# A change to a kernel

A Trainium2 kernel in raw Bass. Each change is traced through the code before it is run; then its result is given, and at the end why.

## The inputs

From the reference program:

~~~python
kernel_name = 'mk_seq_postln_d2_jaxref_r8_347a53'
~~~

The reference program's inputs, by name, type and shape:

~~~text
L0_attn_x: float32 [16, 256, 128]
L0_attn_ln1_g: float32 [128]
L0_attn_ln1_b: float32 [128]
L0_attn_w_qkv: float32 [128, 384]
L0_attn_b_qkv: float32 [384]
L0_attn_w_out: float32 [128, 128]
L0_attn_b_out: float32 [128]
L0_attn_ln2_g: float32 [128]
L0_attn_ln2_b: float32 [128]
L0_attn_w1: float32 [128, 512]
L0_attn_b1: float32 [512]
L0_attn_w2: float32 [512, 128]
L0_attn_b2: float32 [128]
L0_ffn_gate_weight: float32 [8, 128]
L0_ffn_w1: float32 [8, 512, 128]
L0_ffn_b1: float32 [8, 512]
L0_ffn_w2: float32 [8, 128, 512]
L0_ffn_b2: float32 [8, 128]
L1_attn_Wq: float32 [128, 128]
L1_attn_Wk: float32 [128, 128]
L1_attn_Wv: float32 [128, 128]
L1_attn_Wo: float32 [128, 128]
L1_attn_bo: float32 [128]
L1_ffn_gate_w: float32 [128, 8]
L1_ffn_w1: float32 [8, 128, 512]
L1_ffn_b1: float32 [8, 512]
L1_ffn_w2: float32 [8, 512, 128]
L1_ffn_b2: float32 [8, 128]
~~~

## The kernel

This version passes the check below. Parts that the changes do not touch are left out, as marked.

~~~python
import concourse.bass as bass
from concourse import mybir
from contextlib import ExitStack
P = 128
NB, TB, C = 16, 256, 128
T = NB * TB
NT = T // P
H, HD = 16, 8
BK = 64
E, F = 8, 512
FB = F // P
CT = 512
NC_ = T // CT
EPS = 1e-5
# ... lines 15 to 37 left out
class Tally:
    def __init__(self, eng, sem, per, b):
        self.eng, self.sem, self.per, self.b, self.n = eng, sem, per, b, 0
    def inc(self, ins):
        ins.then_inc(self.sem, 1)
        self.n += 1
    def wait(self):
        self.eng.wait_ge(self.sem, self.b * self.per + self.n)
    def link(self, ins):
        self.inc(ins)
        self.wait()
class Turn:
    def __init__(self, i, off):
        self.n, self.p, self.half = i * 2 + off, off % 2, i + off // 2
        self.first = isinstance(i, int) and i * 2 + off < 1
        self.early = isinstance(i, int) and i * 2 + off < 2
def wait(eng, sem, value):
    if isinstance(value, int) and value <= 0:
        return
    eng.wait_ge(sem, value)
def settle(eng, passed):
    eng.sem_inc(passed, 1)
# ... lines 60 to 67 left out
    def sb(self, name, shape, dt=F32):
        return self.ctx.enter_context(self.nc.sbuf_tensor(f"{self.tag}__{name}", shape, dt))
    def ps(self, name, shape, dt=F32):
        return self.ctx.enter_context(self.nc.psum_tensor(f"{self.tag}__{name}", shape, dt))
    def sem(self, name):
        self.sems.append(self.nc.alloc_semaphore(f"{self.tag}__{name}"))
        return self.sems[-1]
# ... lines 75 to 90 left out
def unpacked(m, name):
    dt, parts = PACKS[name]
    whole = m.sb(name, [P, sum(numbers(shape) for _, shape in parts)], dt)
    at, views = 0, {}
    for part, shape in parts:
        v = whole[:, at:at + numbers(shape)]
        at += numbers(shape)
        if len(shape) == 2:
            v = v.rearrange("p (a b) -> p a b", a=shape[0])
        if len(shape) == 3:
            v = v.rearrange("p (a b c) -> p a b c", a=shape[0], b=shape[1])
        views[part] = v
    return whole, views
# ... lines 104 to 122 left out
def attention_0(nc, d, keep, rows):
    with ExitStack() as ctx:
        m = Mem(nc, ctx, "a")
        (a32, f32), (a16, f16), (abf, bf16) = (unpacked(m, n) for n in ("a32", "a16", "abf"))
# ... lines 127 to 129 left out
        ident, ident16, identb, causal = keep["ident"], f16["ident16"], bf16["identb"], bf16["causal"]
        bo = m.sb("bo", [P, P])
# ... lines 132 to 136 left out
        mv = m.sb("mv", [P, 2, 2])
        half = m.sb("half", [P, 2])
        rstd = m.sb("rstd", [P, 2])
        hn = m.sb("hn", [P, 2, C])
# ... lines 141 to 143 left out
        low = m.sb("low", [P, 2, TB], F16)
# ... lines 145 to 155 left out
        S = m.ps("S", [P, 2, 512])
# ... lines 157 to 159 left out
        WA = m.ps("WA", [P, 512])
        WB = m.ps("WB", [P, 512])
        MT = MI[:, 0:256].bitcast(F16).rearrange("p (a b) -> p a b", a=4)
        loaded = m.sem("loaded")
        cleared = m.sem("cleared")
# ... lines 165 to 167 left out
        var_done = m.sem("var_done")
        rstd_done = m.sem("rstd_done")
        pool_ln = m.sem("pool_ln")
        passed_pool, passed_dve = m.sem("passed_pool"), m.sem("passed_dve")
        hn_done = m.sem("hn_done")
        lift_full, lift_free = m.sem("lift_full"), m.sem("lift_free")
        qk_full, low_done = m.sem("qk_full"), m.sem("low_done")
        proj_full, proj_free = m.sem("proj_full"), m.sem("proj_free")
        vproj_full, va_done = m.sem("vproj_full"), m.sem("va_done")
        out_full = m.sem("out_full")
        high_done = m.sem("high_done")
# ... lines 179 to 186 left out
        causal_done = m.sem("causal_done")
        pv_done = m.sem("pv_done")
        ot_free = m.sem("ot_free")
# ... lines 190 to 196 stand in the diff
        scale = float(HD) ** -0.5
        block = ctx.enter_context(nc.Block())
# ... lines 199 to 211 stand in the diff
                    sp.wait_ge(hn_done, i // 5 + 1)
                sp.dma_start(blanks[:, i], blank[:]).then_inc(blanked, 16)
# ... lines 214 to 220 stand in the diff
            pool.memset(mpad[:], 0.0).then_inc(cleared, 1)
            pool.wait_ge(cleared, 1)
            for v in va:
                pool.memset(v[:, :, :, HD:HD + 1], 1.0).then_inc(cleared, 1)
            pool.wait_ge(cleared, 4)
# ... lines 226 to 237 stand in the diff
                        ins = pool.tensor_tensor(keep["xs"][:, 2 * n + a, :], x[:, 2 * n + a, :], bo[:], ALU.add)
                    ins.then_inc(xb_done, 1)
                if what == "weights":
                    for u in (2 * k, 2 * k + 1):
                        pool.wait_ge(exp_done, n * 8 + u + 1)
                        settle(pool, passed_pool)
                        v = pt[:, u % 4, :].rearrange("p (a i) -> p a i", a=8)
                        pool.affine_select(out=v, in_=v, compare_op=ALU.is_ge, fill=0.0, base=BK,
                                           pattern=[[0, 8], [1, BK]],
                                           channel_multiplier=-1).then_inc(causal_done, 1)
# ... lines 248 to 256 stand in the diff
                        ins = act.activation(hT[:, BK:BK + TB], WA[:, 0:TB], ACT.Identity, scale=g1, bias=s1)
                    if n >= 4:
                        ins = act.activation(aT[:], WA[:, TB:2 * TB], ACT.Copy)
                    ins.then_inc(lift_free, 1)
                if what == "qk":
# ... lines 262 to 265 left out
                    ins.then_inc(high_done, 1)
                if what == "proj":
                    act.wait_ge(proj_full, n * 4 + k + 1)
# ... lines 269 to 277 left out
                if what == "weights":
                    for u in (2 * k, 2 * k + 1):
                        act.wait_ge(st_full, n * 8 + u + 1)
                        wait(act, pv_done, n * 8 + u - 3)
                        act.activation(pt[:, u % 4, :], ST[:, u % 2, :], ACT.Exp, scale=scale).then_inc(exp_done, 1)
                if what == "copy":
                    act.wait_ge(pv_done, n * 8 + 4 * k + 4)
                    wait(act, back_full, n * 2 - 1 + k)
                    act.activation(ots[:, k, :], OT[:], ACT.Copy).then_inc(ot_free, 1)
# ... lines 287 to 295 stand in the diff
                    t = Tally(dve, ln, 3, n)
                    for a in range(2):
                        t.inc(dve.bn_stats(st[:, a, :], x[:, 2 * n + a, :]))
                    t.wait()
                    settle(dve, passed_dve)
                    t.inc(dve.bn_aggr(mv[:, 0, :], st[:, 0, :]))
                    dve.bn_aggr(mv[:, 1, :], st[:, 1, :]).then_inc(var_done, 1)
                if what == "norm":
                    wait(dve, lift_full, n)
                    dve.wait_ge(rstd_done, n + 1)
                    dve.tensor_scalar(hn[:, 0, :], x[:, 2 * n, :], mv[:, 0, 0:1], rstd[:, 0:1],
                                      ALU.subtract, ALU.mult)
                    dve.tensor_scalar(hn[:, 1, :], x[:, 2 * n + 1, :], mv[:, 1, 0:1], rstd[:, 1:2],
                                      ALU.subtract, ALU.mult).then_inc(hn_done, 1)
                if what == "low":
                    dve.wait_ge(high_done, n + 1)
                    for a in range(2):
                        ins = dve.scalar_tensor_tensor(out=low[:, a, :], in0=WA[:, a * TB:(a + 1) * TB],
# ... lines 314 to 327 left out
                if what == "mpad":
                    dve.wait_ge(s_free, n * 8 + 4 * k + 4)
                    wait(dve, mt_full, n * 2 - 1 + k)
                    t = Tally(dve, mx_own, 2, n)
# ... lines 332 to 340 left out
                if what == "back":
                    o4 = MI[:].rearrange("p (g a e) -> p g a e", g=4, e=32)
                    dve.wait_ge(back_full, n * 2 + k + 1)
                    t = Tally(dve, norm_own, 2, n)
# ... lines 345 to 347 left out
                    ins = dve.tensor_tensor(ob[n % 2][:, k, :].rearrange("p (a g e) -> p g a e", a=4, g=4),
                                            o4[:, :, :, 0:HD], rc4[:, :, :, None].to_broadcast([P, 4, 4, HD]),
                                            ALU.mult)
                    ins.then_inc(back_free, 1)
                if what == "output":
                    dve.wait_ge(out_full, n + 1)
                    dve.wait_ge(xb_done, n + 1)
                    t = Tally(dve, x1_own, 1, n)
                    x1, xs = keep["x1"][:, 2 * n:2 * n + 2, :], keep["xs"][:, 2 * n:2 * n + 2, :]
                    t.inc(dve.tensor_tensor(x1, WB[:, 0:TB].rearrange("p (t c) -> p t c", t=2), xs, ALU.add))
                    t.wait()
                    dve.tensor_tensor(xs, x1, x[:, 2 * n:2 * n + 2, :], ALU.add).then_inc(x1_done, 1)
# ... lines 360 to 367 stand in the diff
            def step(what, n, k):
                if what == "lift":
                    wait(pe, lift_free, n)
                    wait(pe, proj_free, min(n * 4 - 1, NB * 4))
                    if n < NB:
                        pe.wait_ge(hn_done, n + 1)
                        for a in range(2):
                            ins = pe.transpose(WA[:, a * P:(a + 1) * P], hn[:, a, :], ident[:])
                    if n >= 4:
                        pe.wait_ge(back_free, n * 2 - 6)
                        for a in range(2):
                            ins = pe.transpose(WA[:, TB + a * P:TB + (a + 1) * P], ob[n % 2][:, a, :], ident[:])
                    ins.then_inc(lift_full, 1)
                if what == "qk":
                    pe.wait_ge(lift_free, n + 1)
                    pe.matmul(WA[:, 0:TB], wq[:], hT[:, BK:BK + TB], start=True, stop=True)
# ... lines 384 to 389 stand in the diff
                        wait(pe, x1_done, n - 3)
                    wait(pe, proj_free, n * 4 + k - 1 if k > 1 else 0)
                    for a in range(2):
                        dst, g, w = (WA, WB)[k % 2][:, a * TB:(a + 1) * TB], 2 * (k % 2) + a, k // 2
                        pe.matmul(dst, spread[:, 2 * w, g, :], high[:, w, :], start=True, stop=False)
                        ins = pe.matmul(dst, spread[:, 2 * w + 1, g, :], low[:, w, :], start=False, stop=True)
                    ins.then_inc(proj_full, 1)
# ... lines 397 to 449 left out
                if what == "back":
                    pe.wait_ge(ot_free, n * 2 + k + 1)
                    mi_taken(min(n * 2 + 3 + k, 2 * NB), n * 2 + k)
                    for a in range(4):
                        ins = pe.transpose(MI[:, a * P:(a + 1) * P], ots[:, k, a * P:(a + 1) * P], ident[:])
                    ins.then_inc(back_full, 1)
                if what == "output":
                    pe.wait_ge(lift_free, n + 5)
# ... lines 458 to 464 left out
M_JOBS = NC_
PAIRS_0 = NC_ * E
JOBS = M_JOBS + PAIRS_0
# ... lines 468 to 474 stand in the diff
    return ("m", s, 0) if s < M_JOBS else ("e", (s - M_JOBS) // E, (s - M_JOBS) % E)
def is_pair(s):
    return M_JOBS <= s < JOBS
# ... lines 478 to 491 left out
def places_0():
    order = [j for _, j in folds_0()]
    chunk = lambda j: job(j)[1]
    place = {j: k for k, j in enumerate(order)}
    opens = {j for k, j in enumerate(order) if all(chunk(i) != chunk(j) for i in order[:k])}
    closes = {j: s for k, (s, j) in enumerate(folds_0()) if all(chunk(i) != chunk(j) for i in order[k + 1:])}
    ended = {s + 1: chunk(j) for j, s in closes.items()}
    return place, opens, set(closes), ended
def uses_0(ended):
# ... lines 501 to 512 left out
            left.append(("sum", s - COUNT_0))
        if s == COUNT_0 + ROUNDS + 2:
            left.append(("gates", 0))
    return {u: k for k, u in enumerate(left)}, {u: k for k, u in enumerate(right)}
# ... lines 517 to 528 stand in the diff
        accm = m.sb("accm", [P, 2, CT])
        acc = m.sb("acc", [P, NC_, CT])
        tmp = m.sb("tmp", [P, CT])
        b2s = m.sb("b2s", [P, E])
        half = m.sb("half", [P, 4])
# ... lines 534 to 537 left out
        mv = m.sb("mv", [P, 4, 2])
        rstd = m.sb("rstd", [P, 4])
        r = m.sb("r", [P, 4, C])
# ... lines 541 to 547 stand in the diff
        Ls = m.sb("Ls", [P, N])
        below = m.sb("below", [P, 3, N])
        ones = m.sb("ones", [P, P])
# ... lines 551 to 558 left out
        add = m.sb("add", [P, 1], U32)
        kth = m.sb("kth", [P, 1])
        gt = m.sb("gt", [P, N])
        gT = m.sb("gT", [P, 2, P])
        HB = m.ps("HB", [P, 4, CT])
# ... lines 564 to 576 stand in the diff
        left, right = uses_0(ended)
        order = [j for _, j in folds_0()]
        xa, xs, x1, ident = keep["xa"], keep["xs"], keep["x1"], keep["ident"]
        def toks(c):
            return slice(c * CT, (c + 1) * CT)
        def tiles(c):
            return slice(4 * c, 4 * c + 4)
        def weights_of(s):
            kind, _, e = job(s)
# ... lines 586 to 596 stand in the diff
            eng.wait_ge(s_["qb_full"], right[use] + 1)
# ... lines 598 to 609 stand in the diff
            sp.wait_ge(s_["sent"], 16)
            for k, j in enumerate(order):
                _, c, e = job(j)
                wait(sp, s_["g_used"], k - G_RING + 1)
                sp.dma_start(G[:, k % G_RING], gates[e:e + 1, toks(c)].to_broadcast([P, CT])
                             ).then_inc(s_["g_in%d" % (k % G_RING)], 16)
        @block.gpsimd
        def _(pool):
            pool.memset(half[:], -0.5).then_inc(s_["half_set"], 1)
            pool.wait_ge(s_["half_set"], 1)
            done = 0
            for s in range(BEGIN, END):
                c = s + 2
                if 0 <= c < M_JOBS:
                    pool.wait_ge(s_["xh0_done"], c + 1)
                    pool.tensor_tensor(xl[:, toks(c)], h2[:], xh[:, toks(c)], ALU.subtract).then_inc(s_["xl0_done"], 1)
                if 0 <= s - 1 < M_JOBS or s in ended:
                    pool.wait_ge(s_["var_done"], done + 1)
                    settle(pool, s_["passed_pool"])
                    t = Tally(pool, s_["pool1"], 1, done)
                    t.link(pool.tensor_scalar(rstd[:], mv[:, :, 1], EPS, 1.0, ALU.add, ALU.mult))
                    pool.tensor_tensor(rstd[:], rstd[:], half[:], ALU.pow).then_inc(s_["rstd_done"], 1)
                    done += 1
                c = s + 4
                if 0 <= c < M_JOBS:
                    pool.wait_ge(s_["var0_done"], c + 1)
                    settle(pool, s_["passed_pool"])
                    t = Tally(pool, s_["pool0"], 1, c)
                    t.link(pool.tensor_scalar(rstd0[:], mv0[:, :, 1], EPS, 1.0, ALU.add, ALU.mult))
                    pool.tensor_tensor(rstd0[:], rstd0[:], half[:], ALU.pow).then_inc(s_["rstd0_done"], 1)
                c = s - 2
                if 0 <= c < M_JOBS:
                    pool.wait_ge(s_["xh1_done"], c + 1)
                    pool.tensor_tensor(xl[:, toks(c)], xT[:], xh[:, toks(c)], ALU.subtract).then_inc(s_["xl1_done"], 1)
        @block.scalar
        def _(act):
            act.wait_ge(s_["loaded"], 16)
            def hidden(j):
# ... lines 648 to 650 left out
                for f in range(FB):
                    act.wait_ge(s_["h_full"], 4 * j + f + 1)
                    wait(act, s_["lo%d_done" % (f // 2)], j - 1)
                    at = weights_of(j) * FB + f
# ... lines 655 to 661 left out
            def split(j):
                act.wait_ge(s_["wl%d" % (j % 2)], 32 * (j // 2 + 1))
# ... lines 664 to 666 left out
                ins.then_inc(s_["w_high"], 1)
            for s in range(BEGIN, END):
# ... lines 669 to 675 left out
                if 0 <= c < M_JOBS:
                    right_full(act, "lift", c)
                    wait(act, s_["xl0_done"], c)
# ... lines 679 to 681 left out
                    act.activation(xh[:, toks(c)], h2[:], ACT.Copy).then_inc(s_["xh0_done"], 1)
# ... lines 683 to 687 left out
                if 0 <= c < M_JOBS:
# ... lines 689 to 692 left out
                    act.activation(xT[:], QB[:], ACT.Copy).then_inc(s_["qb_free"], 1)
                    act.wait_ge(s_["qb_free"], right[("turn", c)] + 1)
                    act.activation(xh[:, toks(c)], xT[:], ACT.Copy).then_inc(s_["xh1_done"], 1)
# ... lines 696 to 698 left out
        def _(dve):
# ... lines 700 to 705 left out
            def low(j, i):
# ... lines 707 to 778 left out
            for s in range(BEGIN, END):
# ... lines 780 to 788 left out
                if 0 <= c < M_JOBS:
                    if c:
                        right_full(dve, "lift", c - 1)
                    dve.wait_ge(s_["rstd0_done"], c + 1)
                    for a in range(4):
                        ins = dve.tensor_scalar(hn[:, a, :], x1[:, 4 * c + a, :], mv0[:, a, 0:1], rstd0[:, a:a + 1],
                                                ALU.subtract, ALU.mult)
                        ins.then_inc(s_["hn_done"], 1) if a == 3 else first.inc(ins)
# ... lines 797 to 813 left out
                if post:
# ... lines 815 to 825 left out
                    for a in range(4):
                        ins = dve.bn_aggr(mv[:, a, :], st[:, a, :])
                        ins.then_inc(s_["var_done"], 1) if a == 3 else norms.inc(ins)
# ... lines 829 to 831 left out
                if 0 <= c < M_JOBS:
# ... lines 833 to 836 left out
                    for a in range(4):
                        ins = dve.bn_aggr(mv0[:, a, :], st0[:, a, :])
                        ins.then_inc(s_["var0_done"], 1) if a == 3 else first.inc(ins)
                if post:
                    c = post[1]
                    closed += 1
                    dve.wait_ge(s_["rstd_done"], closed)
# ... lines 844 to 847 left out
                if s == BEGIN + 1 or 0 <= s - 5 < E:
                    j = 0 if s == BEGIN + 1 else s - 4
                    e = (j + E) % (E + 1)
                    dve.wait_ge(s_["w_high"], j + 1)
# ... lines 852 to 855 left out
                    ins.then_inc(s_["w_done"], 1)
                    if j == 0:
                        dve.wait_ge(s_["loaded"], 16)
# ... lines 859 to 862 left out
        def _(pe):
# ... lines 864 to 867 left out
            def hidden(j):
                kind, c, e = job(j)
                pe.wait_ge(s_["xl0_done" if kind == "m" else "xl1_done"], c + 1)
                pe.wait_ge(s_["w_done"], 1 if kind == "m" else e + 2)
# ... lines 872 to 892 left out
            for s in range(BEGIN, END):
# ... lines 894 to 920 left out
                if 0 <= c < M_JOBS:
                    wait(pe, s_["qb_free"], right[("lift", c)])
                    pe.wait_ge(s_["hn_done"], c + 1)
# ... lines 924 to 959 left out
def blocks_1(nc, m, d, keep, rows, parts, out, banks, att):
    SS, BA, BB, BC, BD = banks
    c32, f32 = unpacked(m, "c32")
    estart, before, steps, number, lane = (f32[n] for n in ("estart", "before", "steps", "number", "lane"))
    xa, base, G, ident, ident16 = keep["xa"], keep["base"], keep["G"], keep["ident"], keep["ident16"]
# ... lines 965 to 989 left out
    which = m.sb("which", [P, 2, 2])
# ... lines 991 to 995 left out
    NG = NT // 4
# ... lines 997 to 999 left out
    mv = [m.sb(f"mv{q}", [P, 4, 2]) for q in range(NG)]
    rstd = [m.sb(f"rstd{q}", [P, 4]) for q in range(NG)]
    shift = [m.sb(f"shift{q}", [P, 4]) for q in range(NG)]
    half = m.sb("half", [P, 4])
    TP = [v[:, 0:BLOCK].bitcast(F16).rearrange("p (i t) -> p i t", i=2) for v in (BA, BB)]
    HB = SS[:].rearrange("p (k i) (f t) -> p k i f t", k=2, f=2)
    YB = [v[:, 0:2 * P].rearrange("p (a c) -> p a c", a=2) for v in (BC, BD)]
# ... lines 1007 to 1019 left out
    def fetch(eng, k):
        for p in range(RING):
            eng.wait_ge(s["scat%d" % p], 32 * ((NBLK - p + RING - 1) // RING))
        for q in range(NG):
            eng.dma_start(yb[q][:, k], both[:, k, 4 * q:4 * q + 4, :]).then_inc(s["got%d" % q], 16)
    loads = [(c32[:], d["c32"]), (b1[:], d["e1_b1"]), (b2[:], d["e1_b2"])]
    def early(sp):
        for dst, src in loads:
            sp.dma_start(dst, src).then_inc(s["loaded"], 16)
    def sync(sp):
        sp.wait_ge(s["table_done"], 1)
        for b in range(NBLK):
            wait(sp, s["tp_full"], b - XIN + 1)
            wait(sp, s["dest_done"], b - XIN + 1)
            at = sp.value_load(row_at[0:1, b:b + 1], min_val=0, max_val=NROWS - BLOCK)
            if b == 0:
                for p in range(SENT):
                    sp.wait_ge(att["sent%d" % p], NB // 2 // SENT * 128)
# ... lines 1038 to 1040 left out
        for q in range(NG):
            sp.wait_ge(s["xo_done"], q + 1)
            sp.dma_start(out[:, 4 * q:4 * q + 4, :], xo[q][:]).then_inc(s["stored"], 16)
        sp.wait_ge(s["stored"], 16 * NG)
    def normal(pool, q):
        pool.wait_ge(s["var_done"], q + 1)
# ... lines 1047 to 1049 left out
        pool.tensor_tensor(rstd[q][:], rstd[q][:], half[:], ALU.pow).then_inc(s["rstd_done"], 1)
    def gpsimd(pool):
        pool.memset(half[:], -0.5).then_inc(s["half_set"], 1)
        pool.wait_ge(s["half_set"], 1)
# ... lines 1054 to 1062 left out
    def scalar(act):
# ... lines 1064 to 1085 left out
        act.wait_ge(s["loaded"], 16 * len(loads))
# ... lines 1087 to 1105 left out
    def moved(dve, q):
        dve.wait_ge(s["rstd_done"], q + 1)
        dve.scalar_tensor_tensor(out=shift[q][:], in0=mv[q][:, :, 0], scalar=-1.0, in1=rstd[q][:],
                                 op0=ALU.mult, op1=ALU.mult).then_inc(s["shift_done"], 1)
    def vector(dve):
        settle(dve, s["dve_out"])
        dve.wait_ge(s["loaded"], 16 * len(loads))
# ... lines 1113 to 1128 left out
        c.link(dve.scalar_tensor_tensor(out=first[:], in0=eb[:], scalar=float(ROWS_OF), in1=inside[:],
                                        op0=ALU.mult, op1=ALU.add))
# ... lines 1131 to 1167 left out
        for q in range(NG):
# ... lines 1169 to 1174 left out
            for a in range(4):
                ins = dve.bn_aggr(mv[q][:, a, :], st[q % 2][:, a, :])
                ins.then_inc(s["var_done"], 1) if a == 3 else c.inc(ins)
# ... lines 1178 to 1180 left out
    def tensor(pe):
# ... lines 1182 to 1190 left out
        def hidden(b):
# ... lines 1192 to 1194 left out
            for f in range(FB):
                if f % 2 == 0:
                    wait(pe, s["gelu_done"], 2 * b - 3 + f // 2)
                dst, cut = HB[:, b % 2, f // 2, f % 2], ds(at[b] + f * P, P)
# ... lines 1199 to 1203 left out
        def down(b):
# ... lines 1205 to 1207 left out
            for a in range(2):
                dst, t = YB[p][:, a], slice(a * P, (a + 1) * P)
                for f in range(FB):
                    cut = ds(at[b] + f * P, P)
                    pe.matmul(dst, hh[p][:, f, t], w2h[:, cut], start=(f == 0), stop=False)
                    pe.matmul(dst, hh[p][:, f, t], w2l[:, cut], start=False, stop=False)
                    ins = pe.matmul(dst, hl[p][:, f, t], w2h[:, cut], start=False, stop=(f == FB - 1))
# ... lines 1215 to 1217 left out
        for h in range(2):
            ins = pe.transpose(GT[:, h], G[:, 16 * h:16 * h + 16].rearrange("p t e -> p (t e)"), ident[:])
# ... lines 1220 to 1232 left out
        pe.wait_ge(s["loaded"], 16 * len(loads))
        for q in range(NG):
# ... lines 1235 to 1242 left out
            pe.matmul(SUM[q][:], ident[:], xa[:, 4 * q:4 * q + 4, :].rearrange("p a c -> p (a c)"), start=False, stop=False)
        for q in range(NG):
            pe.wait_ge(s["got%d" % q], 32)
            for k in range(2):
                ins = pe.matmul(SUM[q][:], ident[:], yb[q][:, k].rearrange("p a c -> p (a c)"), start=False, stop=(k == 1))
            ins.then_inc(s["sum_full"], 1)
    return early, sync, gpsimd, scalar, vector, tensor
# ... lines 1250 to 1262 stand in the diff
        ks = [m.sb(f"ks{p}", [P, TB], F16) for p in range(3)]
        va = [m.sb(f"va{p}", [P, 2, LH, 32]) for p in range(3)]
        gv = m.sb("gv", [P, 2, GW + 1])
# ... lines 1266 to 1285 left out
        half = m.sb("half", [P, 2])
        r = m.sb("r", [P, 2, C])
        st = m.sb("st", [P, 2, 6])
        mv = m.sb("mv", [P, 2, 2])
        rstd = m.sb("rstd", [P, 2])
# ... lines 1291 to 1310 left out
        base, G = keep["base"], keep["G"]
        share = w1.shape[1] // NB
        stage = m.sb("stage", [P, 2, 2, share])
        split_to = ((w1, keep["w1h"], keep["w1l"]), (w2, keep["w2h"], keep["w2l"]))
        SS = m.ps("SS", [P, LH, 512])
        BA, BB, BC, BD = (m.ps(n, [P, 512]) for n in ("BA", "BB", "BC", "BD"))
# ... lines 1317 to 1323 stand in the diff
                 "r_own var_done pool_ln rstd_done xn_done high_rows rows_done lg_own lg_done ld_done le_done rank_own "
                 "eq_done rank_done chosen_done gk_done sc_own slot_done words_done scaled "
                 "passed_pool passed_dve landed0 landed1 split_high split_low")
        s = {n: m.sem(n) for n in names.split()}
        for p in range(SENT):
            s["sent%d" % p] = m.sem("sent%d" % p)
        def row_free(eng, q):
            wait(eng, s["sent%d" % (q % SENT)], q // SENT * 128)
# ... lines 1332 to 1350 stand in the diff
                    wait(sp, s["split_low"], n - 1)
                    for a, (src, _, _) in enumerate(split_to):
                        sp.dma_start(stage[:, n % 2, a],
                                     src[:, n * share:(n + 1) * share]).then_inc(s["landed%d" % (n % 2)], 16)
            parts_1(step)
            sync(sp)
        @block.gpsimd
        def _(pool):
            pool.memset(half[:], -0.5)
# ... lines 1360 to 1363 left out
            pool.memset(mpad[:], 0.0).then_inc(s["cleared"], 1)
            pool.wait_ge(s["cleared"], 1)
            for v in va:
                pool.memset(v[:, :, :, HD:HD + 1], 1.0).then_inc(s["cleared"], 1)
            pool.memset(gv[:, :, GW:GW + 1], 1.0).then_inc(s["cleared"], 1)
            for w in words:
                pool.memset(w[:, :, C + 5], 0.0)
            pool.memset(chosen[:, 4], 0.0).then_inc(s["cleared"], 1)
            ready(pool)
            def step(what, n):
                if what == "bias":
                    pool.wait_ge(s["lift_full"], n + 1)
                    for a in range(2):
                        ins = pool.tensor_tensor(xa[:, 2 * n + a, :], xa[:, 2 * n + a, :], bo[:], ALU.add)
                    ins.then_inc(s["xb_done"], 1)
                if what == "split":
                    pool.wait_ge(s["split_high"], n + 1)
                    for a, (_, w_high, w_low) in enumerate(split_to):
                        cut = slice(n * share, (n + 1) * share)
                        ins = pool.tensor_tensor(w_low[:, cut], stage[:, n % 2, a], w_high[:, cut], ALU.subtract)
# ... lines 1384 to 1400 left out
                if what == "join" and n < NB + 4:
                    n = n - 4
                    pool.wait_ge(s["var_done"], n + 1)
# ... lines 1404 to 1406 left out
                    pool.tensor_tensor(rstd[:], rstd[:], half[:], ALU.pow).then_inc(s["rstd_done"], 1)
# ... lines 1408 to 1417 left out
        def _(act):
            ready(act)
            def step(what, n):
                if what == "lift":
                    act.wait_ge(s["lift_full"], n + 1)
                    act.activation(xT[:], BA[:, 0:TB], ACT.Copy).then_inc(s["lift_free"], 1)
                if what == "project":
                    act.wait_ge(s["proj_full"], n + 1)
                    wait(act, s["low_done"], n)
                    act.activation(high[:, 0], BA[:, 0:TB], ACT.Copy)
                    act.activation(high[:, 1], BA[:, TB:2 * TB], ACT.Identity,
                                   bias=cols[:, 0:1]).then_inc(s["high_done"], 1)
# ... lines 1430 to 1432 left out
                if what == "weights":
                    act.wait_ge(s["st_full"], n + 1)
                    wait(act, s["pv_full"], n)
                    act.activation(pt[:], SS[:, :, 0:3 * P], ACT.Exp, scale=scale).then_inc(s["exp_done"], 1)
                if what == "features":
                    wait(act, s["kf_done"], n)
                    wait(act, s["pv_full"], n - 2)
                    for a, bank in enumerate((BC, BD)):
# ... lines 1441 to 1445 left out
                        act.activation(ke[:, a], kn[:, a], ACT.Exp).then_inc(s["ke_done"], 1)
                    wait(act, s["qt_full"], n)
                    act.activation(qe[:], qd[:], ACT.Exp).then_inc(s["qe_done"], 1)
                if what == "lower":
                    act.wait_ge(s["lower_full"], n - 3)
# ... lines 1451 to 1454 left out
                    ins.then_inc(s["lower_free"], 1)
# ... lines 1456 to 1468 left out
                if what == "split":
                    act.wait_ge(s["landed%d" % (n % 2)], 32 * (n // 2 + 1))
                    act.activation(stage[:, n % 2], stage[:, n % 2], ACT.Copy, scale=WS).then_inc(s["scaled"], 1)
# ... lines 1472 to 1475 left out
                if what == "rank":
                    act.wait_ge(s["ld_done"], n + 1)
                    act.activation(le[:], ld[:], ACT.Exp).then_inc(s["le_done"], 1)
# ... lines 1479 to 1481 left out
        def _(dve):
            ready(dve)
            def step(what, n):
                if what == "low":
                    dve.wait_ge(s["high_done"], n + 1)
# ... lines 1487 to 1542 left out
                if what == "linear":
                    dve.wait_ge(s["lin_full"], n + 1)
                    wait(dve, s["lower_full"], n)
# ... lines 1546 to 1556 left out
                if what == "join":
                    dve.wait_ge(s["join_full"], n - 3)
# ... lines 1559 to 1570 left out
                    ins.then_inc(s["join_free"], 1)
                    dve.wait_ge(s["join_free"], n - 3)
                    if n < NB + 4:
# ... lines 1574 to 1579 left out
                        dve.bn_aggr(mv[:, 1, :], st[:, 1, :]).then_inc(s["var_done"], 1)
                if what == "norm":
                    dve.wait_ge(s["rstd_done"], n + 1)
# ... lines 1583 to 1632 left out
        def _(pe):
            ready(pe)
            def step(what, n):
                if what == "lift":
                    wait(pe, s["low_done"], min(n, NB))
                    wait(pe, s["lower_free"], min(n - 3, NB + 1))
                    wait(pe, s["lift_free"], n)
                    for a in range(2):
                        ins = pe.transpose(BA[:, a * P:(a + 1) * P], xa[:, 2 * n + a, :], ident[:])
                    ins.then_inc(s["lift_full"], 1)
                if what == "project":
                    pe.wait_ge(s["lift_free"], n + 1)
                    pe.matmul(BA[:, 0:TB], wql[:], xT[:], start=True, stop=True)
                    pe.matmul(BA[:, TB:2 * TB], wkl[:], xT[:], start=True, stop=True).then_inc(s["proj_full"], 1)
# ... lines 1647 to 1718 left out
                if what == "back":
                    wait(pe, s["q2_done"], min(n + 2, NB))
                    wait(pe, s["join_free"], n)
                    pe.wait_ge(s["ots_done"], n + 1)
                    for k in range(2):
                        ins = pe.transpose(BB[:, k * P:(k + 1) * P], ots[:, k * P:(k + 1) * P], ident[:])
                    ins.then_inc(s["back_full"], 1)
                if what == "lower":
                    wait(pe, s["low_done"], min(n, NB))
                    wait(pe, s["lower_free"], n - 4)
                    if n < NB + 4:
                        pe.wait_ge(s["ob_done"], n - 3)
                        pe.wait_ge(s["lin_done"], n - 3)
                        for a in range(2):
                            ins = pe.transpose(BA[:, a * P:(a + 1) * P], ob[:, a, :], ident[:])
                    if n >= 5:
                        pe.wait_ge(s["xn_done"], n - 4)
                        for a in range(2):
                            ins = pe.transpose(BA[:, TB + a * P:TB + (a + 1) * P], xa[:, 2 * (n - 5) + a, :], ident[:])
                    ins.then_inc(s["lower_full"], 1)
                if what == "join":
                    wait(pe, s["q2_done"], min(n - 1, NB))
                    wait(pe, s["ob_done"], min(n - 3, NB))
                    wait(pe, s["join_free"], n - 4)
                    pe.wait_ge(s["lower_free"], min(n - 3, NB + 1))
# ... lines 1744 to 1747 left out
                    if n >= 7 and n % 2:
# ... lines 1749 to 1752 left out
                        for a in range(4):
                            ins = pe.matmul(BB[:, at + (a + 1) * E:at + 5 * E].rearrange("p (a e) -> p a e", e=E), ones[:],
                                            chosen[:, a:a + 1].to_broadcast([P, 4 - a, E]), start=False,
# ... lines 1756 to 1760 left out
                    ins.then_inc(s["join_full"], 1)
            parts_1(step)
            tensor(pe)
def program(nc, d, out):
    gates0 = nc.dram_tensor("gates0", [E, T], F32, kind="Internal").ap()
    rows = nc.dram_tensor("rows", [NROWS, ROW], F32, kind="Internal").ap()
    parts = nc.dram_tensor("parts", [2 * T, C], F32, kind="Internal").ap()
    with ExitStack() as ctx:
# ... lines 1769 to 1776 stand in the diff
        with ExitStack() as c2:
# ... lines 1778 to 1784 stand in the diff
    lead = w.shape[:-1]
    out = np.zeros(lead + (rows, 4, 32), w.dtype)
    v = w.reshape(lead + (rows, 4, HD))
# ... lines 1788 to 1790 left out
def constants():
# ... lines 1792 to 1794 left out
    c["ident"] = np.eye(P, dtype=np.float32)
# ... lines 1796 to 1816 left out
    c["tok"] = (np.arange(NT)[None, :] * P + np.arange(P)[:, None]).astype(np.float32)
# ... lines 1818 to 1827 left out
    low = np.zeros((P, 2), np.float32)
    for g in range(4):
        low[32 * g + 16:32 * g + 24, 0] = -1.0
        low[32 * g + 8:32 * g + 16, 1] = -1.0
# ... lines 1832 to 1906 left out
~~~

## The check

Each version is built for the chip and then run in the instruction-level simulator with its race detector on. The run must end, and the outputs must be finite and agree with the reference within bounds. A version can fail by a data race, a semaphore race, a deadlock, NaN or inf, wrong values, a read of memory that it has not written, or a refusal by the build. The simulator fills memory that was never written with NaN and refuses most reads of bytes that still belong to an earlier tile. The race detector takes semaphore waits and drains, with what follows from them, as order. Queue order serves between TensorE's matmuls and transposes, except in the row-tile case below; on another engine it does not order a compute instruction's write after an earlier compute instruction's read, whatever the distance. It also counts as data races, when nothing orders them, two engines on one PSUM bank and 32-partition quadrant, reads included; two matmuls from different row tiles of one tiling mode into one bank and quadrant; and two Pool instructions in which different Q7 cores both read or both write the same 16 partitions, the cores being counted from each operand's start partition. A wait on an engine's compute instruction covers its earlier compute instructions. Most reads of SBUF or PSUM bytes last written under another tensor's name are refused, padding included.

## Change 1, to the kernel above

~~~diff
--- before.py
+++ after.py
@@ -190,7 +190,9 @@
         norm_own = m.sem("norm_own")
         x1_own = m.sem("x1_own")
         x1_done = m.sem("x1_done")
-        LOADS = 10
+        LOADS = 8
+        first_in, half_set, warm = m.sem("first_in"), m.sem("half_set"), m.sem("warm")
+        scrap = m.sb("scrap", [P, 2])
         def rows_landed(eng, n):
             eng.wait_ge(x_first if n < 2 else x_rest, 16)
         g1, s1 = cols[:, 0:1], cols[:, 1:2]
@@ -199,13 +201,16 @@
         @block.sync
         def _(sp):
             sp.dma_start(x[:, 0:4, :], d["x"][:, 0:4, :]).then_inc(x_first, 16)
-            for dst, src in ((a32[:], d["a32"]), (ident[:], d["ident"]), (a16[:], d["a16"]), (abf[:], d["abf"]),
+            for dst, src in ((ident[:], d["ident"]), (a32[:], d["a32"])):
+                sp.dma_start(dst, src).then_inc(first_in, 16)
+            for dst, src in ((a16[:], d["a16"]), (abf[:], d["abf"]),
                              (bo[:], d["b_out"].to_broadcast([P, C])), (bv[:], d["b_v"]),
                              (ks[0][:, :, 0:BK], d["kpad"]), (ks[1][:, :, 0:BK], d["kpad"]),
                              (ks[2][:, :, 0:BK], d["kpad"]),
                              (keep["gate0"][:], d["gate0"])):
                 sp.dma_start(dst, src).then_inc(loaded, 16)
             sp.dma_start(x[:, 4:NT, :], d["x"][:, 4:NT, :]).then_inc(x_rest, 16)
+            keep["fetch_dense"](sp)
             sp.wait_ge(blank_set, 1)
             for i in range(BLANKS * NC_):
                 if i % 5 == 0:
@@ -214,7 +219,15 @@
             sp.wait_ge(blanked, 16 * BLANKS * NC_)
         @block.gpsimd
         def _(pool):
-            pool.memset(half[:], -0.5)
+            def power(n):
+                pool.wait_ge(var_done, n + 1)
+                settle(pool, passed_pool)
+                t = Tally(pool, pool_ln, 1, n)
+                t.link(pool.tensor_scalar(rstd[:], mv[:, :, 1], EPS, 1.0, ALU.add, ALU.mult))
+                pool.tensor_tensor(rstd[:], rstd[:], half[:], ALU.pow).then_inc(rstd_done, 1)
+            pool.memset(half[:], -0.5).then_inc(half_set, 1)
+            pool.wait_ge(half_set, 1)
+            power(0)
             for v in va:
                 pool.memset(v[:], 0.0)
             pool.memset(hT[:, 0:BK], 0.0)
@@ -226,12 +239,8 @@
             pool.memset(blank[:], BLANK).then_inc(blank_set, 1)
             pool.wait_ge(loaded, 16 * LOADS)
             def step(what, n, k):
-                if what == "stats":
-                    pool.wait_ge(var_done, n + 1)
-                    settle(pool, passed_pool)
-                    t = Tally(pool, pool_ln, 1, n)
-                    t.link(pool.tensor_scalar(rstd[:], mv[:, :, 1], EPS, 1.0, ALU.add, ALU.mult))
-                    pool.tensor_tensor(rstd[:], rstd[:], half[:], ALU.pow).then_inc(rstd_done, 1)
+                if what == "stats" and n:
+                    power(n)
                 if what == "norm":
                     rows_landed(pool, n)
                     for a in range(2):
@@ -248,9 +257,13 @@
             parts_0(step)
         @block.scalar
         def _(act):
-            act.wait_ge(loaded, 16 * LOADS)
-            act.wait_ge(cleared, 4)
+            act.wait_ge(half_set, 1)
+            act.activation(scrap[:], half[:], ACT.Exp).then_inc(warm, 1)
+            act.wait_ge(first_in, 32)
             def step(what, n, k):
+                if what == "proj" and n == 0 and k == 0:
+                    act.wait_ge(loaded, 16 * LOADS)
+                    act.wait_ge(cleared, 4)
                 if what == "lift":
                     act.wait_ge(lift_full, n + 1)
                     if n < NB:
@@ -287,9 +300,11 @@
             parts_0(step)
         @block.vector
         def _(dve):
-            dve.wait_ge(loaded, 16 * LOADS)
-            dve.wait_ge(cleared, 4)
             def step(what, n, k):
+                if what == "low" and n == 0:
+                    dve.wait_ge(first_in, 32)
+                    dve.wait_ge(loaded, 16 * LOADS)
+                    dve.wait_ge(cleared, 4)
                 if what == "stats":
                     rows_landed(dve, n)
                     wait(dve, rstd_done, n)
@@ -360,8 +375,7 @@
             parts_0(step)
         @block.tensor
         def _(pe):
-            pe.wait_ge(loaded, 16 * LOADS)
-            pe.wait_ge(cleared, 4)
+            pe.wait_ge(first_in, 32)
             def mi_taken(shifts, backs):
                 wait(pe, mt_free, shifts)
                 wait(pe, back_free, backs)
@@ -384,6 +398,9 @@
                     pe.matmul(WA[:, TB:2 * TB], wk[:], hT[:, BK:BK + TB], start=True,
                               stop=True).then_inc(qk_full, 1)
                 if what == "proj":
+                    if n == 0 and k == 0:
+                        pe.wait_ge(loaded, 16 * LOADS)
+                        pe.wait_ge(cleared, 4)
                     pe.wait_ge(low_done, n + 1)
                     if k == 1:
                         wait(pe, va_done, n)
@@ -468,7 +485,6 @@
 COUNT_0 = M_JOBS + 2
 ROUNDS = 15
 FOLD_0 = COUNT_0 + ROUNDS + 6
-SPARE = 6
 G_RING = 8
 BEGIN, END = -4, JOBS + 3
 def job(s):
@@ -517,12 +533,11 @@
 def dense_0(nc, d, keep, gates, rows):
     with ExitStack() as ctx:
         m = Mem(nc, ctx, "d")
-        d32, f32 = unpacked(m, "d32")
+        f32, stage = keep["d32"], keep["stage"]
         b1, cols, b2, bitf = f32["b1"], f32["cols"], f32["b2"], f32["bitf"]
         bits = f32["bits"].bitcast(U32)
         xh, xl = m.sb("xh", [P, T], F16), m.sb("xl", [P, T], F16)
         w1h, w1l, w2h, w2l = (m.sb(n, [P, (E + 1) * FB * P], F16) for n in ("w1h", "w1l", "w2h", "w2l"))
-        stage = m.sb("stage", [P, 2, 2, FB * P])
         hf = m.sb("hf", [P, 2, FB, CT])
         hh = m.sb("hh", [P, 2, FB, CT], F16)
         hl = m.sb("hl", [P, 2, FB, CT], F16)
@@ -541,7 +556,6 @@
         hn = m.sb("hn", [P, 4, C])
         h2 = m.sb("h2", [P, CT])
         xT = m.sb("xT", [P, CT])
-        spare = m.sb("spare", [P, SPARE, CT])
         G = m.sb("G", [P, G_RING, CT])
         N = NT * E
         L = keep["logits"][:].rearrange("p a e -> p (a e)")
@@ -564,13 +578,12 @@
         YB = m.ps("YB", [P, 2, CT])
         PB = m.ps("PB", [P, CT])
         QB = m.ps("QB", [P, CT])
-        names = ("loaded half_set w_high w_done var0_done rstd0_done hn_done lift_done xl0_done "
+        names = ("half_set w_high w_done var0_done rstd0_done hn_done lift_done xl0_done "
                  "ln0 ln1 pool0 pool1 passed_pool passed_dve h_full h_free hi_done lo0_done lo1_done y_full yf0 yf1 macc_done "
                  "pb_full pb_free qb_full qb_free xh0_done xT_done xh1_done xl1_done var_done rstd_done xn_done "
                  "own counted raw_done gt_done sent g_used acc_done fold_own b2_done")
         s_ = {n: m.sem(n) for n in names.split()}
-        for p in range(2):
-            s_["wl%d" % p] = m.sem("wl%d" % p)
+        s_["loaded"], s_["wl0"], s_["wl1"] = keep["d32_in"], keep["wl0"], keep["wl1"]
         for p in range(G_RING):
             s_["g_in%d" % p] = m.sem("g_in%d" % p)
         place, opens, closes, ended = places_0()
@@ -586,11 +599,12 @@
             return E if kind == "m" else e
         def raw(s):
             i = s - M_JOBS
-            if i < SPARE:
-                return spare[:, i]
-            i -= SPARE
-            v = (x1 if i < NC_ else xs)[:, tiles(i % NC_), :]
-            return v.rearrange("p a c -> p (a c)")
+            if i < 2 * NC_:
+                v = (x1 if i < NC_ else xs)[:, tiles(i % NC_), :]
+                return v.rearrange("p a c -> p (a c)")
+            i -= 2 * NC_
+            return (hn[:].rearrange("p a c -> p (a c)"), h2[:], xT[:], stage[:, 0, 0], stage[:, 0, 1],
+                    stage[:, 1, 0], stage[:, 1, 1])[i]
         def left_full(eng, *use):
             eng.wait_ge(s_["pb_full"], left[use] + 1)
         def right_full(eng, *use):
@@ -598,12 +612,12 @@
         block = ctx.enter_context(nc.Block())
         @block.sync
         def _(sp):
-            sp.dma_start(d32[:], d["d32"]).then_inc(s_["loaded"], 16)
-            for j in range(E + 1):
-                wait(sp, s_["w_done"], j - 1)
+            for j in range(2, E + 1):
+                sp.wait_ge(s_["w_done"], j - 1)
                 for a, n in enumerate(("w1", "w2")):
-                    src = d["m_" + n] if j == 0 else d["e0_" + n][:, (j - 1) * CT:j * CT]
-                    sp.dma_start(stage[:, j % 2, a], src).then_inc(s_["wl%d" % (j % 2)], 16)
+                    sp.dma_start(stage[:, j % 2, a], d["e0_" + n][:, (j - 1) * CT:j * CT]
+                                 ).then_inc(s_["wl%d" % (j % 2)], 16)
+            keep["fetch_att"](sp)
             sp.wait_ge(s_["gt_done"], 1)
             cells = gates.rearrange("e (t j) -> (e t) j", j=P).rearrange("(a p) j -> p a j", p=P)
             sp.dma_start(cells, gT[:]).then_inc(s_["sent"], 16)
@@ -1250,13 +1264,12 @@
 def attention_1(nc, d, keep, rows, parts, out, w1, w2):
     with ExitStack() as ctx:
         m = Mem(nc, ctx, "b")
-        (b32, f32), (b16, f16), (bbf, bf16) = (unpacked(m, n) for n in ("b32", "b16", "bbf"))
+        f32, f16, bf16, bo = (keep[n] for n in ("b32", "b16", "bbf", "bo"))
         wql, wkl, wg, wo = f32["wql"], f32["wkl"], f32["wg"], f32["wo"]
         cols = f32["cols"]
         same_head, before, gate1 = f32["same_head"][0:GW], f32["before"], f32["gate1"]
         ident16, identb, causal, causalT = f16["ident16"], bf16["identb"], bf16["causal"], bf16["causalT"]
         ident, xa = keep["ident"], keep["xa"]
-        bo = m.sb("bo", [P, P])
         xT = m.sb("xT", [P, TB])
         high = m.sb("high", [P, 2, TB], F16)
         qs = [m.sb(f"qs{p}", [P, TB], F16) for p in range(2)]
@@ -1317,7 +1330,7 @@
         OT, LN = SS[:, 0, 0:2 * P], SS[:, 1, 0:2 * GW]
         MT = BB[:, 0:P].bitcast(F16).rearrange("p (k q) -> p k q", k=2)
         CX = BC[0:GW, 0:3 * (GW + 1)].rearrange("p (u e) -> p u e", u=3)
-        names = ("loaded cleared lift_full lift_free lower_full lower_free join_full join_free proj_full high_done "
+        names = ("cleared lift_full lift_free lower_full lower_free join_full join_free proj_full high_done "
                  "low_done s_full mx_own max_done mpad_done back_full norm_own ob_done ctx_full ctx_own "
                  "ctx_done qt_full qt_done mt_full q2_done st_full exp_done wide_full "
                  "qd_done ke_done keys_done kf_done qe_done q_own qr_done pv_full ots_done lin_full lin_done xb_done "
@@ -1332,19 +1345,15 @@
         keep["ident16"] = ident16
         early, sync, gpsimd, scalar, vector, tensor = blocks_1(nc, Mem(nc, ctx, "c"), d, keep, rows, parts, out,
                                                                (SS, BA, BB, BC, BD), s)
-        loads = [(b32[:], d["b32"]), (b16[:], d["b16"]), (bbf[:], d["bbf"]), (bo[:], d["b_bo"].to_broadcast([P, C])),
-                 (base[:], d["first_row"])]
         scale = float(HD) ** -0.5
         heads = lambda v: v.rearrange("p a (h e) -> p a h e", e=HD)
         toks = lambda n: slice(n * TB, (n + 1) * TB)
         def ready(eng):
-            eng.wait_ge(s["loaded"], 16 * len(loads))
+            eng.wait_ge(keep["att_in"], 16 * 5)
             eng.wait_ge(s["cleared"], 6)
         block = ctx.enter_context(nc.Block())
         @block.sync
         def _(sp):
-            for dst, src in loads:
-                sp.dma_start(dst, src).then_inc(s["loaded"], 16)
             early(sp)
             def step(what, n):
                 if what == "fetch":
@@ -1769,8 +1778,26 @@
         m = Mem(nc, ctx, "keep")
         keep = {"ident": m.sb("ident", [P, P]), "gate0": m.sb("gate0", [P, E]),
                 "xa": m.sb("xa", [P, NT, C]), "logits": m.sb("logits", [P, NT, E])}
+        tiles = {}
+        for n in ("b32", "b16", "bbf"):
+            tiles[n], keep[n] = unpacked(m, n)
+        keep["bo"], keep["base"], keep["att_in"] = m.sb("bo", [P, P]), m.sb("base", [P, E]), m.sem("att_in")
+        def fetch_att(sp):
+            for dst, src in ((tiles["b32"][:], d["b32"]), (tiles["b16"][:], d["b16"]), (tiles["bbf"][:], d["bbf"]),
+                             (keep["bo"][:], d["b_bo"].to_broadcast([P, C])), (keep["base"][:], d["first_row"])):
+                sp.dma_start(dst, src).then_inc(keep["att_in"], 16)
+        keep["fetch_att"] = fetch_att
         with ExitStack() as c1:
             m1 = Mem(nc, c1, "dense")
+            d32, keep["d32"] = unpacked(m1, "d32")
+            keep["stage"] = m1.sb("stage", [P, 2, 2, FB * P])
+            keep["d32_in"], keep["wl0"], keep["wl1"] = m1.sem("d32_in"), m1.sem("wl0"), m1.sem("wl1")
+            def fetch_dense(sp):
+                sp.dma_start(d32[:], d["d32"]).then_inc(keep["d32_in"], 16)
+                for j, (w1, w2) in enumerate(((d["m_w1"], d["m_w2"]), (d["e0_w1"][:, 0:CT], d["e0_w2"][:, 0:CT]))):
+                    for a, src in enumerate((w1, w2)):
+                        sp.dma_start(keep["stage"][:, j, a], src).then_inc(keep["wl%d" % j], 16)
+            keep["fetch_dense"] = fetch_dense
             keep["x1"], keep["xs"] = m1.sb("x1", [P, NT, C]), m1.sb("xs", [P, NT, C])
             attention_0(nc, d, keep, rows)
             dense_0(nc, d, keep, gates0, rows)
@@ -1778,7 +1805,7 @@
             m2 = Mem(nc, c2, "routed")
             for n in ("w1h", "w1l", "w2h", "w2l"):
                 keep[n] = m2.sb(n, [P, E * FB * P], F16)
-            keep["base"], keep["G"] = m2.sb("base", [P, E]), m2.sb("G", [P, NT, E])
+            keep["G"] = m2.sb("G", [P, NT, E])
             attention_1(nc, d, keep, rows, parts, out, d["e1_w1"], d["e1_w2"])
 def heads_to_rows(w, rows, copies=(0, 1, 2)):
     import numpy as np
~~~

### Trace

1. Hunks in order:
   - attention_0: `LOADS` 10→8; new semaphores `first_in`, `half_set`, `warm`; new tile `scrap`.
   - SP: `ident` and `a32` now raise `first_in`; `fetch_dense` is called.
   - Pool: `power(0)` moves ahead of the memsets; step "stats" runs only for n>0.
   - ACT, DVE, PE: the opening waits on `loaded` and `cleared` move into the first "proj", "low" and "proj".
   - dense_0: `SPARE` and `spare` go; `d32`, `stage`, `wl0`, `wl1` and the `loaded` semaphore come from `keep`; `raw` is remapped; the SP loop starts at j=2; `fetch_att` is called.
   - attention_1: `b32`, `b16`, `bbf`, `bo`, `base` come from `keep`; `ready` waits on `att_in`.
   - program: the new tiles and both fetch functions.

2. Load counts. The old list held a32, ident, a16, abf, bo, bv, three ks and gate0, which is 10. Now two raise `first_in` to 32 and eight raise `loaded` to 128. Both waits ask for the full total, so no partial mix of the 16 engine increments can meet them; the Trainium skill's DMA page says only the full count means that the data landed.

3. Pool's start. `half` is written with `half_set`, and `pool.wait_ge(half_set, 1)` precedes `power(0)`. `power(0)` waits for `var_done` 1. Can DVE reach it? DVE no longer waits on anything first: "stats" 0 needs only `rows_landed(dve, 0)`, that is `x_first`, and `wait(dve, rstd_done, 0)` is skipped. So `var_done` reaches 1, `pool_ln` goes to 1 by the link, and `rstd_done` reaches 1. Pool then does its memsets, reaches `cleared` 4 and waits for `loaded` 128. No cycle: SP issues every load before its first wait, on `blank_set`.

4. Later `power(n)`. It runs at the same place as before with b=n, waiting `pool_ln` at n+1. `stats` 1 on DVE waits `rstd_done` 1 before rewriting `mv`, so Pool's reads of trip 0 are closed. `rstd` of trip 1 needs `var_done` 2, in the unchanged DVE order.

5. ACT's warm-up. `act.activation(scrap[:], half[:], ACT.Exp)` reads a written tile after `half_set` and writes `scrap`, which nothing reads. Pool reads `half` at the same time; two SBUF reads do not conflict. `warm` is never waited on, harmlessly.

6. What ACT does before its gate. "lift" 0 reads WA after `lift_full` 1, plus `g1`, `s1` from `cols` in a32: covered by `first_in` 32. It writes `hT[:, BK:BK + TB]`, while Pool's memset covers `hT[:, 0:BK]`; the ranges are disjoint. "qk" 0 has lines left out; its printed end is `high_done`.

7. What PE does before its gate. "lift" 0 reads `hn` after `hn_done` 1 and `ident` under `first_in`. "qk" reads `wq`, `wk` and only `hT[:, BK:BK + TB]`, after `lift_free` 1. Could the v projection read `hT[:, 0:BK]` before `cleared`? Its lines are left out, but "proj" with k==1 holds `wait(pe, va_done, n)`, which waits only for the v projections before n, so the v projection of n likely follows proj(n,1), hence the gate. "lift" 1 waits `proj_free` 3, so it follows too.

8. What DVE does before "low" 0: "stats" and "norm", on `x`, `st`, `mv`, `rstd`, `hn`. None is loaded by the gated DMAs or cleared by Pool, and "norm" 0 waits `rstd_done` 1. Then low(0) waits `first_in`, `loaded`, `cleared`. Pool gets to `cleared` 4 without needing "low", so this cannot lock up.

9. Pool's own use of loaded data: `bo` in "norm", after `loaded` 128. It reads no a32 or ident in the printed lines.

10. Prefetch for dense. `fetch_dense` writes d32 and stage, allocated in `c1` before attention_0's own tiles, so no tile of attention_0 shares their bytes. j=0 takes m_w1/m_w2 into slot 0 with wl0 at 32; j=1 takes columns 0:512 of e0 into slot 1 with wl1 at 32. `split(j)` waits 32*(j//2+1): 32, 32, then 64 for j=2. The j=2 DMA goes after `w_done` 1, which follows slot 0's reads by ACT and DVE; j=8 waits `w_done` 7. This matches the old `wait(sp, s_["w_done"], j - 1)`. An in-flight DMA across the block boundary is met by the `wl` and `d32_in` waits in dense.

11. `raw` capacity. Before: 6+8+8=22. Now 16+7=23, so there is room for i up to 22, s up to 30, with `FOLD_0` = 10+15+6 = 31. Each tuple member is 512 floats: hn is 4×128, h2 and xT are CT, stage rows are FB*P=512.

12. Does `raw` overwrite live data? i=0 is s=8 on x1 chunk 0; i=7 is s=15 on chunk 7; xs takes s=16 to 23. The m-job posts satisfy `0 <= s - 1 < M_JOBS`, ending at s=8, and the first norm of x1 ends well before. The old mapping also overwrote all of x1 and xs before the folds, so the folds need neither.

13. hn, h2, xT at s=24 to 26. Their writers run under `0 <= c < M_JOBS`, early in the loop. Pool's last read of xT raises `xl1_done`, which PE's `hidden` waits on before the first pair that needs it, and a pair's Y comes after that, so the raw write follows. Stage at s=27 to 29: weights end at j=8, s=12, and PE needs `w_done` 9 for e=7 at s=15. These WAR pairs are closed through PE. The lines writing and folding raw are left out.

14. Could a later post use hn again? The printed post statistics go through `r`, `mv`, `rstd`; the four closing lines are left out.

15. fetch_att. Five DMAs give `att_in` 80, and `ready` waits `16 * 5`. The tiles sit in the outermost `keep`, under their own names, not overlapping dense's. `keep["base"]` is set before blocks_1 reads it; `keep["G"]` is still set. `loaded` is dropped from attention_1's names and its two printed uses there are replaced or removed; blocks_1 raises `loaded` against its own dictionary.

16. Space. Dense drops `spare` (12 KiB) and gains the b tiles: three 512-byte weights and the larger `wg`, small tables, 16-bit tables and bo, several KiB. No printed total passes the limit. The semaphore count moves by a few.

17. Weighing: the riskiest new accesses are the raw writes into stage, hn and xT, closed by `pe.wait_ge(s_["w_done"], 1 if kind == "m" else e + 2)` and the `xl1_done` wait; next is PE's early start, closed by `first_in` 32 and the gate in "proj". No fault stands on the printed lines; the forecast is a pass, with residual doubt in the left-out raw and post lines.

Verdict before the run: it passes the check (chance of passing: 82 in 100).

### Result

The version failed with a data race.

~~~text
RaceCondition: Single-core race (core 0)
WRITE(d__xT) without proper synchronization with prior op READ(d__xT) which is Pool instruction #256, but this WRITE is only synchronized with Pool instructions through #255.
Prior Instruction I-7751 :  PL TensorTensor wait:S[d__xh1_done]>=8 out=[dt.float16@d__xl_set+3584:[[4096, 128], [1, 512]]] in=[dt.float32@d__xT_set:[[512, 128], [1, 512]], dt.float16@d__xh_set+3584:[[4096, 128], [1, 512]]] op=AluOpType.subtract  update:S[d__xl1_done]++1
Current Instruction I-9944 : DVE TensorScalarPtr wait:S[d__y_full]>=27 out=[dt.float32@d__xT_set:[[512, 128], [1, 512]]] in=[dt.float32@d__YB_set:[[1024, 128], [1, 512]], dt.float32@d__b2s_set+2:[[8, 128], [1, 1]]] op0=AluOpType.add reverse0=False op1=AluOpType.bypass reverse1=False apply_transpose=False is_tensor_scalar_addr=False is_scalar_tensor_tensor=False is_tensor_tensor_scan=False negate_second_output=False  update:S[d__yf0]++1
~~~

## Trying a fix

Pool's subtract, waiting `xh1_done` 8, reads `d__xT` for chunk 7. DVE's write, waiting `y_full` 27, is job s=26: i is 18, and after `2 * NC_` the new tuple gives index 2, `xT[:]`. Pool makes that read in round 9 and raises `xl1_done` to 8. Pairs run chunk by chunk, so job 26 is chunk 2, and PE's `hidden` has waited only for `xl1_done` 3; chunk 7 starts at s=64. Step 13 took this wait to cover the last read. DVE is ordered after Pool #255, not #256. The `xT[:]` entry in `raw` set it off; the old `spare` had no such reader. DVE needs a wait for `xl1_done` 8 before reusing `xT`. Round 16 of its loop is printed and early enough. The `h2` reads end under `xl0_done`, which PE waits through chunk 7, and `w_done` 9 closes `stage`.

~~~diff
--- before.py
+++ after.py
@@ -860,4 +860,6 @@
                                                 ALU.subtract, ALU.mult)
                         ins.then_inc(s_["xn_done"], 1) if a == 3 else norms.inc(ins)
+                if s == M_JOBS + NC_:
+                    dve.wait_ge(s_["xl1_done"], M_JOBS)
                 if s == BEGIN + 1 or 0 <= s - 5 < E:
                     j = 0 if s == BEGIN + 1 else s - 4
~~~

The wait asks for the final count of `xl1_done`, 8, so it covers every Pool read of `xT`, and through Pool's wait for `xh1_done` 8 also ACT's reads. It stands in round 16, before any result from job 24 on is likely written. Pool reaches the eighth increment in round 9, so no cycle is expected. No space or count changes. The residual risk is a second fault among the left-out fold and closing lines, in `stage` or later. Chance of passing: 82 in 100.

The patched version passed the check.

The pass confirms that the wait orders DVE's write after Pool's last read of `xT`; the patched version was not run on a chip. It cures the fault and keeps all 23 buffers. Calling round 16 "early enough" was a guess at the left-out lines that write `raw`; the pass bears it out. The price is that DVE waits ahead of the job that needs it. The printed lines show no other place to mend.

## Why change 1 failed

The rule that decides the case is in the check: a write needs a path of waits or drains after an earlier read on another engine. A wait for a lower count, reached through a third engine, gives no such path to a later increment.

Before the change `raw` gave job 26 chunk 4 of `xs`: its i of 18, less `SPARE`, is 12. `spare` took only jobs 8 to 13, so the comparison with `spare` under the fix names the wrong buffer for this job. No entry of the old `raw` was `xT`, so `xT` needed no order beyond its own chain.

The Trainium skill's architecture page says that engines synchronise only through semaphores, so on a chip a late Pool read could take DVE's data. How likely that lag is was not measured.

The trace in hindsight. Step 13 went wrong where it says "so the raw write follows", and again, for `xT`, in "These WAR pairs are closed through PE". PE does wait for `xl1_done` 8 before the first pair that needs it, but that pair is the first of chunk 7, at s=64, and the raw write belongs to s=26. The step never computed the value. The printed `job(s)` with the `c + 1` of the wait would have given the chunk of the pair, and so the count that PE had waited for by then.

The same argument does hold for `h2`, since m-job 7 waits for `xl0_done` 8 before any pair. The stage count in step 13 also holds: e=7 waits for `w_done` 9 at s=15.

Step 17 repeats the error by naming "the `xl1_done` wait" as a closing line.

To carry over. When a dead buffer is reused as scratch, compute the semaphore value that its last reader raises and the value that the new writer's chain actually waits for at that trip; a wait of `c + 1` covers the chunks only up to that job's own.
